# A change to a kernel

A Trainium2 kernel in raw Bass. Each change is traced through the code before it is run; then its result is given, and at the end why.

## The inputs

From the reference program:

~~~python
kernel_name = 'mk_gnn_preln_d1_gnn_r8_f48694'
_drawn_inputs = setup_inputs
def setup_inputs(seed: int=0):
    np.random.seed(seed)
    _w = jnp.asarray
    def _rec_inputs():
        import jax
        import jax.numpy as jnp
        _gk = jax.random.key(seed)
        x = -0.0003713 + 1 * jax.random.normal(jax.random.fold_in(_gk, 1), (12500, 128), jnp.float32)
        src = jax.random.randint(jax.random.fold_in(_gk, 2), (200000,), 0, 12500, jnp.int32)
        dst = jax.random.randint(jax.random.fold_in(_gk, 3), (200000,), 0, 12500, jnp.int32)
        _o = jnp.argsort(dst, stable=True)
        src = src[_o]
        dst = dst[_o]
        edge_attr_48 = -4.21973e-05 + 0.999841 * jax.random.normal(jax.random.fold_in(_gk, 11), (200000, 48), jnp.float32)
        return (x, src, dst, edge_attr_48)
    x, src, dst, edge_attr_48 = _rec_inputs()
    def _L0_gnn_setup():
        import jax, jax.numpy as jnp
        import numpy as np
        N_NODES = 12500
        N_EDGES = 200000
        NODE_DIM = 128
        EDGE_DIM = 48
        HID = 256
        OUT_DIM = 128
        IN_DIM = NODE_DIM + EDGE_DIM
        key = jax.random.key(seed)
        ks = jax.random.split(key, 10)
        def glorot(k, fan_in, fan_out):
            s = (6.0 / (fan_in + fan_out)) ** 0.5
            return jax.random.uniform(k, (fan_in, fan_out), jnp.float32, -s, s)
        return {'x': jax.random.normal(ks[0], (N_NODES, NODE_DIM), jnp.float32), 'edge_attr': jax.random.normal(ks[1], (N_EDGES, EDGE_DIM), jnp.float32), 'edge_index': jax.random.randint(ks[2], (2, N_EDGES), 0, N_NODES, jnp.int64), 'W1': glorot(ks[3], IN_DIM, HID), 'b1': jnp.zeros((HID,), jnp.float32), 'W2': glorot(ks[4], HID, HID), 'b2': jnp.zeros((HID,), jnp.float32), 'W3': glorot(ks[5], HID, OUT_DIM), 'b3': jnp.zeros((OUT_DIM,), jnp.float32)}
    _L0_gnn_all = _L0_gnn_setup()
    _L0_gnn_in = {k: v for k, v in _L0_gnn_all.items() if k in ('W1', 'b1', 'W2', 'b2', 'W3', 'b3')}
    del _L0_gnn_all
    return {'x': x, 'src': src, 'dst': dst, 'edge_attr_48': edge_attr_48, 'L0_gnn_W1': _L0_gnn_in['W1'], 'L0_gnn_b1': _L0_gnn_in['b1'], 'L0_gnn_W2': _L0_gnn_in['W2'], 'L0_gnn_b2': _L0_gnn_in['b2'], 'L0_gnn_W3': _L0_gnn_in['W3'], 'L0_gnn_b3': _L0_gnn_in['b3']}
def setup_inputs(seed=0):
    import zlib
    import numpy as np
    out = dict(_drawn_inputs(seed))
    spreads = {'L0_gnn_b1': (0.0, 0.273), 'L0_gnn_b2': (0.0, 0.1), 'L0_gnn_b3': (0.0, 0.1)}
    factors = {}
    for name, (base, spread) in spreads.items():
        noise = np.random.default_rng([zlib.crc32(name.encode()), seed]).standard_normal(out[name].shape)
        drawn = base * np.exp(spread * noise) if base else spread * noise
        out[name] = jnp.asarray(drawn.astype(out[name].dtype))
    for name, factor in factors.items():
        out[name] = (out[name] * factor).astype(out[name].dtype)
    return out
~~~

## The kernel

This version passes the check below. Parts that the changes do not touch are left out, as marked.

~~~python
from contextlib import ExitStack
import concourse.bass as bass
from concourse import mybir
ALU = mybir.AluOpType
ACT = mybir.ActivationFunctionType
AX = mybir.AxisListType
F32 = mybir.dt.float32
F32R = mybir.dt.float32r
I32 = mybir.dt.int32
def gnn_kernel(nc, x, dst, edge_attr, W1, b1, W2, b2, W3, b3, out):
    N, D = x.shape
    E, ED = edge_attr.shape
    HID = W1.shape[1]
    P = 128
    M = HID // P
    EPS = 1e-5
    PER = 4
    GROUP = P * PER
    NG = -(-E // GROUP)
    TAIL_P = (E - (NG - 1) * GROUP) // PER
    NPG = GROUP * N // E
    GPT = 14
    HALF = GPT // 2
    TILE = NPG * GPT
    TP = TILE // PER
    NT = -(-N // TILE)
    LAST_P = (N - (NT - 1) * TILE) // PER
    BANK = 512
    OVER = BANK - TILE
    WINDOW = 42
    REACH = (WINDOW - 1) / 2
    EARLY = 3
    SLACK = EARLY * NPG
    ROWS = 4
    FULL_ROWS = NG // P
    LAST_G = NG - FULL_ROWS * P
    FAR = float(1 << 20)
# ... lines 38 to 40 left out
    SLOT = 8
    STAGED = HALF * WINDOW
    SHIFT = EARLY + 1
    NB = NT + 1
# ... lines 45 to 52 stand in the diff
        if not isinstance(b, int):
            return g0, 0, HALF, HALF
# ... lines 55 to 59 left out
    with ExitStack() as ctx:
        def sb(name, shape, dt=F32):
            return ctx.enter_context(nc.sbuf_tensor(name, shape, dt))
        def ps(name, shape, dt=F32):
            return ctx.enter_context(nc.psum_tensor(name, shape, dt))
        def sem(name):
            return ctx.enter_context(nc.semaphore(name))
# ... lines 67 to 76 left out
        zeros = sb("zeros", [P, 1])
        silu_try = sb("silu_try", [P, 1])
        ident = sb("ident", [P, P])
# ... lines 80 to 83 left out
        dst_rows = sb("dst_rows", [P, ROWS, GROUP], I32)
        rel_rows = sb("rel_rows", [P, ROWS, GROUP])
        farthest = sb("farthest", [P, ROWS])
        centre_i = sb("centre_i", [P, ROWS], I32)
# ... lines 88 to 96 stand in the diff
        any_invalid = sb("any_invalid", [1, 1], I32)
# ... lines 98 to 106 stand in the diff
        stats = sb("stats", [P, PER, 6])
        meanvar = sb("meanvar", [P, 2, PER, 2])
# ... lines 109 to 111 left out
        xn = sb("xn", [P, 2, PER, D])
# ... lines 113 to 117 left out
        h = sb("h", [P, 2 * M, TILE])
        h1, h2 = h[:, 0:M], h[:, M:2 * M]
# ... lines 120 to 125 stand in the diff
        w1x_in = load_w[:, M * HID:(M + 1) * HID]
        w1e_in = load_w[0:ROW2 + ED, (M + 1) * HID:(M + 2) * HID]
        gen_rel = h[:, :, :].rearrange("p m n -> p (m n)")[:, 0:NG * PER].rearrange(
            "p (g j) -> p g j", j=PER)
        tile_cols = xn[:, 1].rearrange("p q d -> p (q d)")[:, 0:TILE]
# ... lines 131 to 147 stand in the diff
        s_const = sem("const_loaded")
        s_first = sem("first_dst_loaded")
        s_dst0 = sem("first_dst_rows_loaded")
        s_dst = sem("dst_loaded")
        s_pool_const = sem("pool_const")
        s_pool_zero = sem("pool_zero")
        s_idx = sem("index_step")
        s_small0 = sem("first_offsets_placed")
        s_small0T = sem("first_offsets_transposed")
        s_off0 = sem("first_offsets_ready")
# ... lines 158 to 164 stand in the diff
        s_gen_relT = sem("general_transposed")
        s_gen_raw = sem("general_edges_loaded")
        s_gen_onehot = sem("general_onehot")
        s_gen_sum = sem("general_summed")
# ... lines 169 to 178 stand in the diff
        s_agg = sem("agg_ready")
        s_agg_hi = sem("agg_hi_ready")
# ... lines 181 to 183 left out
        s_carried = sem("overhang_carried")
        s_x = [sem(f"x_loaded{k}") for k in range(XSLOTS)]
        s_stats = sem("stats_ready")
# ... lines 187 to 192 left out
        s_begun = sem("z3_written_whole")
# ... lines 194 to 207 left out
        def wait(eng, s, count):
            if isinstance(count, int) and count <= 0:
                return
            eng.wait_ge(s, count)
# ... lines 212 to 227 left out
        def has(i, lag, count):
            return not isinstance(i, int) or 0 <= i - lag < count
# ... lines 230 to 234 left out
        def _(sp):
# ... lines 236 to 286 left out
            for a in (0, ROW2):
                sp.dma_start(w1e_in[a:a + ED, :], W1[D:D + ED, :]).then_inc(s_weights, 16)
            load_edges(1, 1, 1)
            sp.dma_start(b1c[:, :], b1.rearrange("(m p) -> p m", p=P), allow_slow_non_contiguous=True).then_inc(s_const, 16)
            sp.dma_start(b2c[:, :], b2.rearrange("(m p) -> p m", p=P), allow_slow_non_contiguous=True).then_inc(s_const, 16)
            sp.dma_start(b3r[:, :], b3.rearrange("(r n) -> r n", r=1).broadcast_to([P, D])).then_inc(s_const, 16)
            sp.dma_start(w3[:, :, :], W3.rearrange("(m p) n -> p m n", p=P)).then_inc(s_const, 16)
            load_x(1, 1)
            for t in (2, 3):
                for half in range(2):
# ... lines 297 to 302 stand in the diff
                                 edge_attr[bass.ds(gr * GROUP, rows * PER), :].rearrange(
                                     "(p j) d -> p (j d)", j=PER)).then_inc(s_gen_raw, 16)
                load(0, P)
                with sp.Fori(1, NG - 1) as gr:
                    sp.wait_ge(s_gen_sum, gr * NT)
                    load(gr, P)
                sp.wait_ge(s_gen_sum, (NG - 1) * NT)
# ... lines 310 to 321 left out
            sp.wait_ge(s_stored[0], 16 * (NT // 2))
            sp.wait_ge(s_stored[1], 16 * (NT // 2 + 3))
        WEIGHTS, CONSTS = 16 * 4, 16 * 4
        @block.gpsimd
        def _(pool):
            pool.iota(window_i[:, :], pattern=[[1, WINDOW]], base=0, channel_multiplier=0).then_inc(s_pool_const, 1)
            pool.iota(centre_i[:, :], pattern=[[NPG * P, ROWS]], base=0,
# ... lines 329 to 334 stand in the diff
            pool.memset(one[:, :], 1.0).then_inc(s_pool_const, 1)
            pool.memset(minus_half[:, :], -0.5).then_inc(s_pool_const, 1)
            pool.memset(agg_hilo[:, :].bitcast(F32), 0.0).then_inc(s_pool_zero, 1)
# ... lines 338 to 343 stand in the diff
                wait(pool, s_xn, i - 1)
                wait(pool, s_nmr, i - 1)
                pool.tensor_tensor(rstd[0:np_, parity], vareps[0:np_, :], minus_half[0:np_, :],
                                   ALU.pow).then_inc(s_rstd, 1)
# ... lines 348 to 360 stand in the diff
            def step(i, turn):
                parity = turn % 2
                if has(i, 0, NT):
                    nodes = nodes_of(i)
# ... lines 365 to 377 stand in the diff
        def _(act):
            def clear_bank(k):
                act.activation(agg_ps[0:ED, k, :], zeros[0:ED, :].broadcast_to([ED, BANK]),
# ... lines 381 to 390 stand in the diff
                act.activation(rel[:, c * P:c * P + n, :], rows_turned(c).rearrange("p j r -> p r j"),
                               ACT.Copy).then_inc(s_rel, 1)
            def stage_sums(t, parity):
                act.wait_ge(s_summed, t + 1)
                if not isinstance(t, int) or t > 1:
                    act.wait_ge(s_added, added(t - 1))
# ... lines 397 to 410 stand in the diff
                           ACT.Copy).then_inc(s_w_hi, 1)
            act.activation(w1x_hi[:, :], w1x_in, ACT.Copy).then_inc(s_w_hi, 1)
            act.wait_ge(s_pool_zero, 3)
            for a in (0, ROW2):
                act.activation(w1e_hi[a:a + ED, :], w1e_in[a:a + ED, :], ACT.Copy).then_inc(s_w_hi, 1)
            def normalize(i, turn):
                np_ = nodes_p(i)
                parity = turn % 2
                act.wait_ge(s_x[turn], 16 * slot_turn(i, turn, XSLOTS) + (16 if np_ != TP else 0))
# ... lines 420 to 422 left out
                for q in range(PER):
                    ln = act.activation(xn[0:np_, parity, q, :], x_t[0:np_, turn, q, :], ACT.Identity,
                                        bias=nmr[0:np_, parity, q:q + 1], scale=rstd[0:np_, parity, q:q + 1])
                ln.then_inc(s_xn, 1)
            def relu(t):
                n = PER * nodes_p(t)
                act.wait_ge(s_tp, t + 1)
                wait(act, s_z1, M * t)
                act.activation(hT_hi[:, 0:n], tp[:, 0:n], ACT.Relu).then_inc(s_hT, 1)
# ... lines 432 to 442 left out
            def activate2(t, m):
# ... lines 444 to 450 left out
                act.activation(h2[:, m, 0:n], z[:, m, 0:n], ACT.Silu,
                               bias=b2c[:, m:m + 1]).then_inc(s_h2, 1)
            def activate1(t):
                n = PER * nodes_p(t)
                for m in range(M):
                    act.wait_ge(s_z1, M * t + m + 1)
                    wait(act, s_h1_lo, M * (t - 1) + m + 1)
                    act.activation(h1[:, m, 0:n], z[:, m, 0:n], ACT.Silu,
                                   bias=b1c[:, m:m + 1]).then_inc(s_h1, 1)
                    act.wait_ge(s_h1, M * t + m + 1)
                    wait(act, s_z2, M * t)
# ... lines 462 to 472 stand in the diff
                    seed_b3(i - 2)
                if has(i, 2, NT):
# ... lines 475 to 486 left out
                if has(i, 0, NT) and not (isinstance(i, int) and i == NT - 1):
# ... lines 488 to 494 stand in the diff
        @block.vector
        def _(dve):
            links = [0]
            def link(*together):
                links[0] += len(together)
                for ins in together:
                    ins.then_inc(s_idx, 1)
                dve.wait_ge(s_idx, links[0])
            link(*[dve.memset(tile[:, :], 0) for tile in (g["base"], farthest)])
            dve.wait_ge(s_pool_const, 2)
            link(dve.tensor_scalar(window[:, :], window_i[:, :], -REACH, None, ALU.add),
                 dve.tensor_copy(g["centre"][:, :], centre_i[:, :]))
            link(dve.tensor_scalar(g["tilet"][:, :], g["centre"][:, :], 0.5 - TILE / 2, 1.0 / TILE,
                                   ALU.add, ALU.mult))
            link(dve.tensor_scalar(g["tile"][:, :], g["tilet"][:, :], MAGIC, -MAGIC, ALU.add, ALU.add))
# ... lines 510 to 516 stand in the diff
                                   ALU.mult, ALU.add),
                 dve.tensor_scalar(g["if_behind"][:, :], g["parity"][:, :], -2.0 * BANK, float(BANK - TILE),
                                   ALU.mult, ALU.add),
                 dve.scalar_tensor_tensor(g["at_centre"][:, :], g["parity"][:, :], float(BANK), g["in_tile"][:, :],
                                          ALU.mult, ALU.add))
            row_sets = ((P, slice(0, FULL_ROWS)), (LAST_G, slice(FULL_ROWS, ROWS)))
# ... lines 523 to 546 stand in the diff
                 dve.scalar_tensor_tensor(g["ok3"][:, :], g["base"][:, :], 0.0, g["ok2"][:, :],
# ... lines 548 to 560 stand in the diff
                wait(dve, s_eps, i)
                wait(dve, s_nmr, i - 1)
                for q in range(PER):
                    st = dve.bn_stats(stats[0:np_, q, :], x_t[0:np_, turn, q, :])
                st.then_inc(s_stats, 1)
            def aggregate_stats(i, parity):
                np_ = nodes_p(i)
                for q in range(PER):
                    mv = dve.bn_aggr(meanvar[0:np_, parity, q, :], stats[0:np_, q, :])
                mv.then_inc(s_mv, 1)
                dve.wait_ge(s_mv, i + 1)
                wait(dve, s_rstd, i)
                dve.tensor_scalar(vareps[0:np_, :], meanvar[0:np_, parity, :, 1], EPS, None,
                                  ALU.add).then_inc(s_eps, 1)
            def shift_of_norm(i, parity):
                np_ = nodes_p(i)
                dve.wait_ge(s_rstd, i + 1)
                wait(dve, s_xn, i - 1)
                dve.scalar_tensor_tensor(nmr[0:np_, parity], meanvar[0:np_, parity, :, 0], -1.0,
                                         rstd[0:np_, parity], ALU.mult, ALU.mult).then_inc(s_nmr, 1)
            def onehot_of(i, parity, half):
                g0, at, n, _ = groups_of(i, half)
# ... lines 583 to 587 left out
            def make_onehot(i, parity, half):
                wait(dve, s_summed, i - 1)
# ... lines 590 to 602 stand in the diff
                at, n = first % HALF - (SHIFT if b == 0 and first < HALF else 0), last - first
                into = row[:, b * SLOT:(b + many) * SLOT].rearrange("p (b k) -> p b k", k=SLOT)[:, :, at:at + n]
# ... lines 605 to 608 left out
            assert 0 < REST0 < HALF
            offsets_into(direct_row, place_row, 0, SHIFT, HALF)
# ... lines 611 to 639 stand in the diff
            offsets_into(direct_row, place_row, NT, 0, NG + SHIFT - NT * GPT)
            offsets_into(staged_row, node_row, FULL0, HALF, GPT, NT - FULL0)
# ... lines 642 to 663 stand in the diff
                                              rows_turned(c, gen_row_banks).rearrange("p j r -> p r j"))
# ... lines 665 to 680 stand in the diff
                    dve.tensor_copy(gen_cols[:, :], gen_rel[:, bass.ds(gr, 1), :].rearrange(
                        "p g j -> p (g j)")).then_inc(s_gen_chain, 1)
                    with dve.Fori(0, NT) as n:
                        dve.wait_ge(s_gen_chain, gr * (2 * NT + 1) + 2 * n + 1 + before)
# ... lines 685 to 689 left out
                        into = agg_carry[0:ED, bass.ds(n * TILE, TILE)]
                        dve.tensor_tensor(into, z3[0:ED, :, :].rearrange("p q d -> p (q d)")[:, 0:TILE], into,
                                          ALU.add).then_inc(s_gen_chain, 1)
                        dve.wait_ge(s_gen_onehot, gr * NT + n + 1)
                        dve.tensor_scalar(gen_cols[:, :], gen_cols[:, :], -float(TILE), None,
                                          ALU.add).then_inc(s_gen_chain, 1)
                    dve.wait_ge(s_gen_chain, gr * (2 * NT + 1) + 2 * NT + 1 + before)
# ... lines 697 to 699 left out
            def carry_over(t, parity):
# ... lines 701 to 708 stand in the diff
                                  agg_carry[:, bass.ds(t * TILE, n)], ALU.add).then_inc(s_agg, 1)
                if has(t, 0, NT - 1):
                    over = agg_carry[:, bass.ds((t + 1) * TILE, OVER)]
                    dve.tensor_tensor(over, agg_ps[0:ED, parity, TILE:BANK], over,
                                      ALU.add).then_inc(s_carried, 1)
            def agg_lo(t):
                n = PER * nodes_p(t)
                dve.wait_ge(s_agg_hi, t + 1)
                dve.tensor_tensor(agg_hilo[ROW2:ROW2 + ED, 0:n], agg[:, 0:n], agg_hilo[0:ED, 0:n].bitcast(F32),
                                  ALU.subtract).then_inc(s_agg_lo, 1)
            def relu_lo(t):
                n = PER * nodes_p(t)
                dve.wait_ge(s_hT, t + 1)
                wait(dve, s_z1, M * t)
                dve.scalar_tensor_tensor(hT_lo[:, 0:n], tp[:, 0:n], 0.0, hT_hi[:, 0:n].bitcast(F32),
                                         ALU.max, ALU.subtract).then_inc(s_hT_lo, 1)
            def h1_lo_part(t, m):
                n = PER * nodes_p(t)
                dve.wait_ge(s_h1_hi, M * t + m + 1)
                wait(dve, s_z2, M * t)
                dve.tensor_tensor(h1_lo[:, m, 0:n], h1[:, m, 0:n], h1_hi[:, m, 0:n].bitcast(F32),
                                  ALU.subtract).then_inc(s_h1_lo, 1)
            def add_x(t, turn):
                np_ = nodes_p(t)
                parity = turn % 2
                dve.wait_ge(s_xn, t + 1)
                wait(dve, s_out, t - 1)
                dve.scalar_tensor_tensor(resid[0:np_, parity].rearrange("p q d -> p (q d)"),
                                         xn[0:np_, parity].rearrange("p q d -> p (q d)"), 0.0,
                                         x_t[0:np_, turn].rearrange("p q d -> p (q d)"),
                                         ALU.max, ALU.add).then_inc(s_plain, 1)
            def finish(t, parity):
# ... lines 741 to 744 left out
                if isinstance(t, int) and t == NT - 1:
                    half = PER // 2
                    dve.tensor_tensor(out_t[0:np_, parity, 0:half], z3[0:np_, 0:half, :], resid[0:np_, parity, 0:half],
                                      ALU.add).then_inc(s_out, 1)
                    dve.wait_ge(s_z3, t + 2)
                    dve.tensor_tensor(out_t[0:np_, parity, half:PER], z3_end[0:np_], resid[0:np_, parity, half:PER],
                                      ALU.add).then_inc(s_out, 1)
                    return
                dve.tensor_tensor(out_t[0:np_, parity], z3[0:np_, :, :], resid[0:np_, parity],
# ... lines 754 to 777 stand in the diff
                if has(i, -2, NT):
                    make_onehot(i + 2, parity, 1)
# ... lines 780 to 785 left out
                if isinstance(i, int) and i == NT - 2:
                    shift_of_norm(i + 1, 1 - parity)
# ... lines 788 to 822 stand in the diff
                        pe.wait_ge(s_gen_onehot, gr * NT + n + 1)
# ... lines 824 to 835 left out
            def offsets_of(b):
# ... lines 837 to 851 stand in the diff
                        slot = 2 * parity + half
                        pe.wait_ge(s_edges[slot], 16 * slot_turn(b, parity) + (16 if full < n else 0))
                        pe.wait_ge(s_onehot, 2 * b + half + 1)
                for at in range(HALF):
                    for j in range(PER):
                        for half in range(2):
# ... lines 858 to 861 left out
                            into = onehot[0:rows, 2 * parity + half, at * PER + j, :]
# ... lines 863 to 870 left out
            def transposes(t, parity):
# ... lines 872 to 874 left out
                for q in range(PER):
                    tr = pe.transpose(tp[:, q * np_:(q + 1) * np_], xn[0:np_, parity, q, :],
# ... lines 877 to 915 left out
            def layer3(t):
# ... lines 917 to 920 left out
                for q in range(PER):
                    into = z3_end[:, q - PER // 2, :] if last and q >= PER // 2 else z3[:, q, :]
# ... lines 923 to 928 left out
            def step(i, turn):
                parity = turn % 2
                if has(i, 2, NT):
                    offsets = layer2(i - 2, i + 1 if has(i, -1, NB) else None)
                elif has(i, -1, NB):
# ... lines 934 to 953 stand in the diff
            pe.wait_ge(s_rel, ROWS)
# ... lines 955 to 957 left out
            for c in range(FULL_ROWS):
                pe.matmul(invalid_sum[:, 0:1], g["invalid"][:, c:c + 1], one[:, :],
# ... lines 960 to 968 stand in the diff
    import numpy as _np
# ... lines 970 to 982 left out
~~~

## The check

Each version is built for the chip and then run in the instruction-level simulator with its race detector on. The run must end, and the outputs must be finite and agree with the reference within bounds. A version can fail by a data race, a semaphore race, a deadlock, NaN or inf, wrong values, a read of memory that it has not written, or a refusal by the build. The simulator fills memory that was never written with NaN and refuses most reads of bytes that still belong to an earlier tile.

## Change 1, to the kernel above

~~~diff
--- before.py
+++ after.py
@@ -45,8 +45,11 @@
     assert EARLY + SHIFT == HALF and NG + SHIFT > NT * GPT and NG + SHIFT <= NT * GPT + HALF
     assert WINDOW <= OVER and FULL_ROWS == ROWS - 1
     LOOP, PE_LOOP = (4, 20, 4), (2, 26, 2)
+    LATE_ZEROS = LOOP[0] - 1
     XSLOTS = 4
-    WARM0, WARM1 = 10, 6
+    WARM0, WARM1 = 3, 6
+    DUMP = 2 * BANK
+    NODES = NT * TILE + OVER
     STEPS = NT + 3
     def groups_of(b, half):
         g0 = b * GPT - SHIFT + half * HALF
@@ -88,9 +91,9 @@
         first_i = sb("first_i", [P, ROWS], I32)
         g = {n: sb("g_" + n, [P, ROWS]) for n in (
             "base", "middle", "minus_middle", "centre", "tilet", "tile", "tile_half", "pair", "parity",
-            "begin", "in_tile", "at_centre", "other", "if_before", "if_behind", "from_centre",
-            "drift", "place", "before", "behind", "moved1", "moved2", "moved3", "ok1", "ok2", "ok3",
-            "valid", "invalid", "far", "chosen", "placed", "shift", "kept", "node")}
+            "begin", "in_tile", "at_centre", "if_before", "if_behind", "from_dump", "from_far_node",
+            "drift", "place", "before", "behind", "moved2", "moved3", "ok1", "ok2", "ok3",
+            "valid", "invalid", "chosen", "placed", "kept", "node")}
         rel = sb("rel", [P, NG, PER])
         direct_row = sb("direct_row", [1, NB * SLOT], I32)
         staged_row = sb("staged_row", [1, NB * SLOT], I32)
@@ -98,9 +101,11 @@
         raw = sb("raw", [P, 4, HALF, PER, ED])
         onehot = sb("onehot", [P, 4, HALF * PER, WINDOW])
         staged = sb("staged", [ED, 2, HALF, WINDOW])
-        agg_carry = sb("agg_carry", [ED, NT * TILE + OVER])
+        agg_carry = sb("agg_carry", [ED, NODES + WINDOW])
         POOL_ZEROS = 2 * TILE
-        ACT_ZEROS = (POOL_ZEROS, 14 * TILE, 25 * TILE, NT * TILE + OVER)
+        COPIED, COPIES = 6 * TILE, 3
+        ZEROED = 4 * TILE
+        assert ZEROED + (COPIES + 1) * COPIED == NT * TILE and LOOP[0] * TILE == ZEROED
         gen_onehot = onehot[:, 2:4].rearrange("p s e w -> p (s e w)")[:, 0:PER * TILE].rearrange(
             "p (j n) -> p j n", j=PER)
         x_t = sb("x_t", [P, XSLOTS, PER, D])
@@ -120,6 +125,7 @@
         h1_hi = sb("h1_hi", [P, M, TILE], F32R)
         h1_lo = sb("h1_lo", [P, M, TILE], F32R)
         ones = resid[:, 1, 0, :]
+        nil = xn[:, 1, 0, :]
         out_t = sb("out_t", [P, 2, PER, D])
         load_w = out_t[:, :, :, :].rearrange("p k q d -> p (k q d)")
         w2_in = load_w[:, 0:M * HID].rearrange("p (m n) -> p m n", m=M)
@@ -131,17 +137,18 @@
         tile_i = resid[:, 1].rearrange("p q d -> p (q d)")[:, 0:TILE].bitcast(I32)
         gen_raw = resid[:, 0].rearrange("p q d -> p (q d)")[:, 0:PER * ED].rearrange("p (j d) -> p j d", j=PER)
         gen_cols = sb("gen_cols", [P, PER])
-        agg_ps = ps("agg_ps", [P, 2, BANK])
+        agg_ps = ps("agg_ps", [P, 3, BANK])
         tp = ps("tp", [P, BANK])
-        stage = ps("stage", [P, BANK])
+        nodes_ps = ps("nodes_ps", [P, BANK])
         z = ps("z", [P, M, BANK])
         z3 = ps("z3", [P, PER, D])
+        stage = agg_ps[:, 2, :]
         z3_end = z[:, 0, 0:PER // 2 * D].rearrange("p (q d) -> p q d", d=D)
         row_banks = (z[:, 0, :], z[:, 1, :], z3[:, :, :].rearrange("p q d -> p (q d)"), tp)
         gen_row_banks = row_banks[0:FULL_ROWS] + (stage,)
         invalid_sum = z[0:1, 1, 500:502]
         place_row = z3[0:1, :, :].rearrange("p q d -> p (q d)")
-        node_row = stage[0:1, :]
+        node_row = nodes_ps[0:1, :]
         def rows_turned(c, banks=row_banks):
             return banks[c][:, 0:PER * (P if c < FULL_ROWS else LAST_G)].rearrange("p (j r) -> p j r", j=PER)
         s_weights = sem("weights_loaded")
@@ -158,7 +165,8 @@
         s_small = sem("small_ready")
         s_smallT = sem("small_transposed")
         s_off = sem("offsets_ready")
-        s_relrow = sem("rel_rows_ready")
+        s_relrow = sem("first_rel_rows_ready")
+        s_relrows = sem("other_rel_rows_ready")
         s_relT = sem("rel_transposed")
         s_rel = sem("rel_ready")
         s_gen_rows = sem("general_rows")
@@ -169,10 +177,10 @@
         s_gen_chain = sem("general_chain")
         s_carry0 = sem("carry_zeroed")
         s_carry0_act = sem("carry_zeroed_by_act")
+        s_carry0_dma = sem("carry_zeroed_by_dma")
         s_edges = [sem(f"edges_loaded{k}") for k in range(4)]
         s_onehot = sem("onehot_ready")
         s_summed = sem("batch_summed")
-        s_stage_clear = sem("stage_clear")
         s_staged = sem("sums_staged")
         s_added = sem("staged_group_added")
         s_clear = sem("bank_clear")
@@ -297,6 +305,10 @@
                     load_edges(t, t % 2, half)
                 if t == 2:
                     load_x(2, 2)
+            zeros_to = agg_carry[:, ZEROED:ZEROED + COPIES * COPIED].rearrange("d (c n) -> d c n", c=COPIES)
+            sp.wait_ge(s_carry0_act, 1)
+            for c in range(COPIES):
+                sp.dma_start(zeros_to[:, c, :], agg_carry[:, ZEROED + COPIES * COPIED:NT * TILE]).then_inc(s_carry0_dma, 16)
             def general_loads():
                 def load(gr, rows):
                     sp.dma_start(gen_raw[0:rows].rearrange("p j d -> p (j d)"),
@@ -329,6 +341,7 @@
                       channel_multiplier=NPG).then_inc(s_pool_const, 1)
             pool.memset(zeros[:, :], 0.0).then_inc(s_pool_const, 1)
             pool.memset(ones, 1.0).then_inc(s_pool_const, 1)
+            pool.memset(nil, 0.0).then_inc(s_pool_const, 1)
             pool.wait_ge(s_pool_const, 4)
             pool.affine_select(out=ident[:, :], in_=ones, compare_op=ALU.is_equal, fill=0.0, base=0,
                                pattern=[[-1, P]], channel_multiplier=1).then_inc(s_pool_const, 1)
@@ -338,6 +351,9 @@
             pool.memset(w1e_hi[:, :].bitcast(F32), 0.0).then_inc(s_pool_zero, 1)
             pool.memset(w1e_lo[:, :].bitcast(F32), 0.0).then_inc(s_pool_zero, 1)
             pool.memset(agg_carry[:, 0:POOL_ZEROS], 0.0).then_inc(s_carry0, 1)
+            pool.memset(agg_carry[:, NODES:NODES + WINDOW], 0.0).then_inc(s_carry0, 1)
+            pool.wait_ge(s_pool_const, 8)
+            pool.iota(tile_i[:, :], pattern=[[1, TILE]], base=0, channel_multiplier=0).then_inc(s_pool_zero, 1)
             def rstd_of(i, parity):
                 np_ = nodes_p(i)
                 pool.wait_ge(s_eps, i + 1)
@@ -348,13 +364,15 @@
             def nodes_of(b):
                 _, nodes = nc.values_load_multi_w_load_instructions(
                     staged_row[0:1, bass.ds(b * SLOT, HALF)], engines=[mybir.EngineType.Pool],
-                    min_val=0, max_val=NT * TILE + OVER - WINDOW,
+                    min_val=0, max_val=NODES,
                     skip_runtime_bounds_check_because="a valid group's first node is a node, else it is the centre")
                 return nodes
-            def add_staged(b, parity, nodes):
+            def add_staged(b, parity, nodes, which=range(HALF)):
                 pool.wait_ge(s_staged, b + 1)
                 wait(pool, s_carried, b)
-                for n in range(HALF):
+                if isinstance(b, int) and b == LATE_ZEROS:
+                    pool.wait_ge(s_carry0_dma, 16 * COPIES)
+                for n in which:
                     wait(pool, s_added, added(b, n))
                     into = agg_carry[:, bass.ds(nodes[n], WINDOW)]
                     pool.tensor_tensor(into, staged[:, parity, n, :], into, ALU.add).then_inc(s_added, 1)
@@ -365,13 +383,12 @@
                     add_staged(i, parity, nodes)
                 if has(i, -1, NT):
                     rstd_of(i + 1, 1 - parity)
-            pool.wait_ge(s_pool_const, 7)
             pool.wait_ge(s_off0, 1)
             nodes = nodes_of(0)
-            pool.wait_ge(s_carry0, 1)
-            add_staged(0, 0, nodes)
+            pool.wait_ge(s_carry0, 2)
+            add_staged(0, 0, nodes, range(0, EARLY))
             rstd_of(0, 0)
-            pool.iota(tile_i[:, :], pattern=[[1, TILE]], base=0, channel_multiplier=0).then_inc(s_pool_zero, 1)
+            add_staged(0, 0, nodes, range(EARLY, HALF))
             rstd_of(1, 1)
             pipeline(pool, step)
         @block.scalar
@@ -381,10 +398,13 @@
                                ACT.Copy).then_inc(s_clear, 1)
             act.wait_ge(s_pool_const, 3)
             act.activation(silu_try[:, :], zeros[:, :], ACT.Silu)
-            def clear_carry(k):
-                a, b = ACT_ZEROS[k:k + 2]
+            def clear_carry(a, b):
                 act.activation(agg_carry[:, a:b], zeros[0:ED, :].broadcast_to([ED, b - a]),
                                ACT.Copy).then_inc(s_carry0_act, 1)
+            def rows_of(c):
+                r = P if c < FULL_ROWS else LAST_G
+                act.activation(rel_rows[0:r, c, :], dst_rows[0:r, c, :], ACT.Identity,
+                               bias=g["minus_middle"][0:r, c:c + 1]).then_inc(s_relrows, 1)
             def rel_of(c):
                 n = P if c < FULL_ROWS else LAST_G
                 act.wait_ge(s_relT, c + 1)
@@ -397,14 +417,15 @@
                 act.activation(staged[:, parity].rearrange("d k w -> d (k w)"),
                                stage[ROW2:ROW2 + ED, 0:STAGED],
                                ACT.Copy).then_inc(s_staged, 1)
-            act.activation(stage[:, :], zeros[:, :].broadcast_to([P, BANK]), ACT.Copy).then_inc(s_stage_clear, 1)
-            for k in range(2):
-                clear_bank(k)
-            clear_carry(0)
+            clear_carry(ZEROED + COPIES * COPIED, NODES)
             rel_of(0)
-            clear_carry(1)
+            act.wait_ge(s_dst, 64)
+            for c in range(1, ROWS):
+                rows_of(c)
+            clear_carry(POOL_ZEROS, ZEROED)
+            rel_of(1)
             stage_sums(0, 0)
-            for c in range(1, ROWS):
+            for c in range(2, ROWS):
                 rel_of(c)
             act.wait_ge(s_weights, WEIGHTS)
             act.activation(w2_hi[:, :, :].rearrange("p m n -> p (m n)"), w2_in.rearrange("p m n -> p (m n)"),
@@ -462,11 +483,14 @@
                     act.activation(h1_hi[:, m, 0:n], h1[:, m, 0:n], ACT.Copy).then_inc(s_h1_hi, 1)
             def step(i, turn):
                 parity = turn % 2
+                first = isinstance(i, int) and i == 1
+                if first:
+                    relu(0)
                 if has(i, 1, NT):
                     split_agg(i - 1)
-                if has(i, 0, NT) and not (isinstance(i, int) and i == 1):
+                if has(i, 0, NT) and not first:
                     stage_sums(i, parity)
-                if has(i, 1, NT):
+                if has(i, 1, NT) and not first:
                     relu(i - 1)
                 last = isinstance(i, int) and i >= NT - 1
                 if last and i == NT + 1:
@@ -488,7 +512,6 @@
                     normalize(i, turn)
                 if isinstance(i, int) and i == NT - 2:
                     normalize(i + 1, (turn + 1) % XSLOTS)
-            clear_carry(2)
             normalize(0, 0)
             stage_sums(1, 1)
             pipeline(act, step)
@@ -510,7 +533,8 @@
             link(dve.tensor_scalar(g["tile_half"][:, :], g["tile"][:, :], 0.5, -0.25, ALU.mult, ALU.add),
                  dve.tensor_scalar(g["begin"][:, :], g["tile"][:, :], float(TILE), None, ALU.mult))
             link(dve.tensor_scalar(g["pair"][:, :], g["tile_half"][:, :], MAGIC, -MAGIC, ALU.add, ALU.add),
-                 dve.tensor_tensor(g["in_tile"][:, :], g["centre"][:, :], g["begin"][:, :], ALU.subtract))
+                 dve.scalar_tensor_tensor(g["in_tile"][:, :], g["centre"][:, :], -float(DUMP), g["begin"][:, :],
+                                          ALU.add, ALU.subtract))
             link(dve.scalar_tensor_tensor(g["parity"][:, :], g["pair"][:, :], -2.0, g["tile"][:, :],
                                           ALU.mult, ALU.add))
             link(dve.tensor_scalar(g["if_before"][:, :], g["parity"][:, :], -2.0 * BANK, float(BANK + TILE),
@@ -523,24 +547,25 @@
             dve.wait_ge(s_first, 48)
             link(*[dve.tensor_copy(g["base"][0:r, c], first_i[0:r, c]) for r, c in row_sets])
             link(dve.tensor_scalar(g["middle"][:, :], g["base"][:, :], REACH, None, ALU.add),
+                 dve.tensor_scalar(g["minus_middle"][:, :], g["base"][:, :], -1.0, -REACH, ALU.mult, ALU.add),
                  dve.tensor_tensor(g["drift"][:, :], g["base"][:, :], g["centre"][:, :], ALU.subtract),
                  dve.tensor_tensor(g["place"][:, :], g["base"][:, :], g["begin"][:, :], ALU.subtract))
-            def rows_of(c):
-                r = P if c < FULL_ROWS else LAST_G
-                dve.tensor_scalar(rel_rows[0:r, c, :], dst_rows[0:r, c, :], g["middle"][0:r, c:c + 1], None,
-                                  ALU.subtract).then_inc(s_relrow, 1)
             def reduce_of(r, c):
                 return dve.tensor_reduce(farthest[0:r, c], rel_rows[0:r, c, :], AX.X, ALU.max,
                                          apply_absolute_value=True)
             dve.wait_ge(s_dst0, 16)
-            link(dve.tensor_scalar(rel_rows[:, 0, :], dst_rows[:, 0, :], g["middle"][:, 0:1], None, ALU.subtract),
-                 dve.scalar_tensor_tensor(g["before"][:, :], g["place"][:, :], 0.0, g["if_before"][:, :],
+            dve.tensor_scalar(rel_rows[:, 0, :], dst_rows[:, 0, :], g["middle"][:, 0:1], None,
+                              ALU.subtract).then_inc(s_relrow, 1)
+            link(dve.scalar_tensor_tensor(g["before"][:, :], g["place"][:, :], 0.0, g["if_before"][:, :],
                                           ALU.is_lt, ALU.mult),
                  dve.scalar_tensor_tensor(g["behind"][:, :], g["place"][:, :], float(TILE), g["if_behind"][:, :],
                                           ALU.is_ge, ALU.mult),
-                 dve.tensor_scalar(g["ok1"][:, :], g["drift"][:, :], -float(SLACK), None, ALU.is_ge))
+                 dve.tensor_scalar(g["ok1"][:, :], g["drift"][:, :], -float(SLACK), None, ALU.is_ge),
+                 dve.tensor_tensor(g["from_dump"][:, :], g["drift"][:, :], g["at_centre"][:, :], ALU.add),
+                 dve.tensor_scalar(g["from_far_node"][:, :], g["base"][:, :], -float(NODES), None, ALU.add))
+            dve.wait_ge(s_relrow, 1)
             link(reduce_of(P, slice(0, 1)),
-                 dve.tensor_tensor(g["moved2"][:, :], g["drift"][:, :], g["before"][:, :], ALU.add),
+                 dve.tensor_tensor(g["moved2"][:, :], g["from_dump"][:, :], g["before"][:, :], ALU.add),
                  dve.scalar_tensor_tensor(g["ok2"][:, :], g["drift"][:, :], float(SLACK), g["ok1"][:, :],
                                           ALU.is_le, ALU.mult))
             link(dve.tensor_tensor(g["moved3"][:, :], g["moved2"][:, :], g["behind"][:, :], ALU.add),
@@ -548,13 +573,10 @@
                                           ALU.is_ge, ALU.mult))
             link(dve.scalar_tensor_tensor(g["valid"][:, 0:1], farthest[:, 0:1], REACH, g["ok3"][:, 0:1],
                                           ALU.is_le, ALU.mult))
-            dve.scalar_tensor_tensor(g["node"][:, 0:1], g["drift"][:, 0:1], g["valid"][:, 0:1],
-                                     g["centre"][:, 0:1], ALU.mult, ALU.add).then_inc(s_small0, 1)
-            dve.scalar_tensor_tensor(g["placed"][:, 0:1], g["moved3"][:, 0:1], g["valid"][:, 0:1],
-                                     g["at_centre"][:, 0:1], ALU.mult, ALU.add).then_inc(s_small0, 1)
-            link(dve.tensor_scalar(g["far"][:, 0:1], g["valid"][:, 0:1], -FAR, FAR, ALU.mult, ALU.add))
-            dve.tensor_scalar(rel_rows[:, 0, :], rel_rows[:, 0, :], g["far"][:, 0:1], None,
-                              ALU.add).then_inc(s_relrow, 1)
+            dve.tensor_scalar(g["node"][:, 0:1], g["from_far_node"][:, 0:1], g["valid"][:, 0:1], float(NODES),
+                              ALU.mult, ALU.add).then_inc(s_small0, 1)
+            dve.tensor_scalar(g["placed"][:, 0:1], g["moved3"][:, 0:1], g["valid"][:, 0:1], float(DUMP),
+                              ALU.mult, ALU.add).then_inc(s_small0, 1)
             def load_stats(i, turn):
                 np_ = nodes_p(i)
                 dve.wait_ge(s_x[turn], 16 * slot_turn(i, turn, XSLOTS) + (16 if np_ != TP else 0))
@@ -590,13 +612,15 @@
                 onehot_of(i, parity, half).then_inc(s_onehot, 1)
             def weights_lo():
                 dve.wait_ge(s_w_hi, 4)
-                dve.wait_ge(s_pool_zero, 4)
+                dve.wait_ge(s_pool_zero, 3)
                 for lo, whole, hi in (
                         (w2_lo[:, :, :].rearrange("p m n -> p (m n)"), w2_in.rearrange("p m n -> p (m n)"),
                          w2_hi[:, :, :].rearrange("p m n -> p (m n)")),
                         (w1x_lo[:, :], w1x_in, w1x_hi[:, :]),
                         (w1e_lo[0:ED, :], w1e_in[0:ED, :], w1e_hi[0:ED, :])):
                     dve.tensor_tensor(lo, whole, hi.bitcast(F32), ALU.subtract).then_inc(s_w_lo, 1)
+            dve.wait_ge(s_rel, 1)
+            make_onehot(0, 0, 0)
             dve.wait_ge(s_small0T, 1)
             def offsets_into(row, of, b, first, last, many=1):
                 g0 = b * GPT - SHIFT + first
@@ -611,29 +635,24 @@
             offsets_into(direct_row, place_row, 1, 0, HALF, FULL0 - 1)
             offsets_into(direct_row, place_row, FULL0, 0, REST0)
             offsets_into(staged_row, node_row, 0, HALF, GPT, FULL0).then_inc(s_off0, 1)
-            dve.wait_ge(s_rel, 1)
-            make_onehot(0, 0, 0)
             make_onehot(0, 0, 1)
-            dve.wait_ge(s_dst, 64)
-            for c in range(1, ROWS):
-                rows_of(c)
-            dve.wait_ge(s_relrow, ROWS)
+            dve.wait_ge(s_relrows, FULL_ROWS)
             link(reduce_of(P, slice(1, FULL_ROWS)), reduce_of(LAST_G, slice(FULL_ROWS, ROWS)))
             link(dve.scalar_tensor_tensor(g["valid"][:, 1:ROWS], farthest[:, 1:ROWS], REACH, g["ok3"][:, 1:ROWS],
                                           ALU.is_le, ALU.mult))
             link(dve.tensor_tensor(g["chosen"][:, 1:ROWS], g["moved3"][:, 1:ROWS], g["valid"][:, 1:ROWS], ALU.mult),
-                 dve.tensor_tensor(g["kept"][:, 1:ROWS], g["drift"][:, 1:ROWS], g["valid"][:, 1:ROWS], ALU.mult),
+                 dve.tensor_tensor(g["kept"][:, 1:ROWS], g["from_far_node"][:, 1:ROWS], g["valid"][:, 1:ROWS], ALU.mult),
                  dve.tensor_scalar(g["invalid"][:, :], g["valid"][:, :], -1.0, 1.0, ALU.mult, ALU.add))
-            dve.tensor_tensor(g["node"][:, 1:ROWS], g["kept"][:, 1:ROWS], g["centre"][:, 1:ROWS],
+            dve.tensor_scalar(g["node"][:, 1:ROWS], g["kept"][:, 1:ROWS], float(NODES), None,
                               ALU.add).then_inc(s_small, 1)
-            dve.tensor_tensor(g["placed"][:, 1:ROWS], g["chosen"][:, 1:ROWS], g["at_centre"][:, 1:ROWS],
+            dve.tensor_scalar(g["placed"][:, 1:ROWS], g["chosen"][:, 1:ROWS], float(DUMP), None,
                               ALU.add).then_inc(s_small, 1)
-            make_onehot(1, 1, 0)
             load_stats(0, 0)
             dve.wait_ge(s_stats, 1)
             aggregate_stats(0, 0)
+            make_onehot(1, 1, 0)
+            shift_of_norm(0, 0)
             make_onehot(1, 1, 1)
-            shift_of_norm(0, 0)
             dve.wait_ge(s_smallT, 1)
             offsets_into(direct_row, place_row, FULL0, REST0, HALF)
             offsets_into(direct_row, place_row, FULL0 + 1, 0, HALF, NT - 1 - FULL0)
@@ -642,22 +661,18 @@
             dve.tensor_reduce(any_invalid[:, :], invalid_sum, AX.X, ALU.max).then_inc(s_off, 1)
             weights_lo()
             dve.wait_ge(s_rel, ROWS)
-            make_onehot(2, 0, 0)
-            load_stats(1, 1)
-            dve.wait_ge(s_stats, 2)
-            aggregate_stats(1, 1)
             def general_path():
                 chain = [0]
                 def step_of(ins):
                     chain[0] += 1
                     ins.then_inc(s_gen_chain, 1)
                     dve.wait_ge(s_gen_chain, chain[0])
-                def turn(rounds, into, shift, sign):
+                def turn(into, shift):
                     for c in range(ROWS):
                         r = P if c < FULL_ROWS else LAST_G
                         dve.tensor_scalar(rel_rows[0:r, c, :], dst_rows[0:r, c, :], shift[0:r, c:c + 1], None,
-                                          sign).then_inc(s_gen_rows, 1)
-                    dve.wait_ge(s_gen_relT, ROWS * (rounds + 1))
+                                          ALU.add).then_inc(s_gen_rows, 1)
+                    dve.wait_ge(s_gen_relT, ROWS)
                     for c in range(ROWS):
                         r = P if c < FULL_ROWS else LAST_G
                         ins = dve.tensor_copy(into[:, c * P:c * P + r, :],
@@ -665,16 +680,13 @@
                     step_of(ins)
                 dve.wait_ge(s_relT, ROWS)
                 step_of(dve.tensor_scalar(g["ok1"][:, :], g["valid"][:, :], FAR, None, ALU.mult))
-                step_of(dve.scalar_tensor_tensor(g["shift"][:, :], g["invalid"][:, :], FAR, g["middle"][:, :],
-                                                 ALU.mult, ALU.add))
                 dve.wait_ge(s_pool_zero, 4)
                 step_of(dve.tensor_copy(tile_cols, tile_i))
-                dve.wait_ge(s_carry0, 1)
-                dve.wait_ge(s_carry0_act, len(ACT_ZEROS) - 1)
-                turn(0, gen_rel, g["ok1"], ALU.add)
-                dve.wait_ge(s_onehot, 5)
+                dve.wait_ge(s_carry0, 2)
+                dve.wait_ge(s_carry0_act, 2)
+                dve.wait_ge(s_carry0_dma, 16 * COPIES)
+                turn(gen_rel, g["ok1"])
                 dve.wait_ge(s_added, added(1))
-                turn(1, rel, g["shift"], ALU.subtract)
                 dve.wait_ge(s_summed, 2)
                 before = chain[0]
                 def group(gr):
@@ -701,8 +713,9 @@
                 n = PER * nodes_p(t)
                 dve.wait_ge(s_summed, t + 2)
                 dve.wait_ge(s_added, added(t + 1))
-                dve.wait_ge(s_carry0, 1)
-                dve.wait_ge(s_carry0_act, len(ACT_ZEROS) - 1)
+                dve.wait_ge(s_carry0_act, 2)
+                if isinstance(t, int) and t == LATE_ZEROS - 1:
+                    dve.wait_ge(s_carry0_dma, 16 * COPIES)
                 wait(dve, s_carried, t)
                 wait(dve, s_agg_lo, t)
                 dve.tensor_tensor(agg[:, 0:n], agg_ps[0:ED, parity, 0:n],
@@ -754,24 +767,38 @@
                                   ALU.add).then_inc(s_out, 1)
             def step(i, turn):
                 parity = turn % 2
-                first = isinstance(i, int) and i == 1
+                if isinstance(i, int) and i == 1:
+                    carry_over(0, 0)
+                    relu_lo(0)
+                    agg_lo(0)
+                    load_stats(1, 1)
+                    dve.wait_ge(s_stats, 2)
+                    aggregate_stats(1, 1)
+                    make_onehot(2, 0, 0)
+                    shift_of_norm(1, 1)
+                    make_onehot(2, 0, 1)
+                    h1_lo_part(0, 0)
+                    h1_lo_part(0, 1)
+                    add_x(0, 0)
+                    make_onehot(3, 1, 0)
+                    load_stats(2, 2)
+                    dve.wait_ge(s_stats, 3)
+                    make_onehot(3, 1, 1)
+                    aggregate_stats(2, 0)
+                    return
                 if has(i, 1, NT):
                     carry_over(i - 1, 1 - parity)
-                if has(i, -2, NB) and not first:
+                if has(i, -2, NB):
                     make_onehot(i + 2, parity, 0)
                 if has(i, 1, NT):
                     agg_lo(i - 1)
                     relu_lo(i - 1)
                 if has(i, 3, NT):
                     finish(i - 3, 1 - parity)
-                if first:
-                    make_onehot(2, 0, 1)
                 if has(i, 0, NT) and not (isinstance(i, int) and i == NT - 1):
                     shift_of_norm(i, parity)
                 if has(i, 1, NT):
                     add_x(i - 1, (turn - 1) % XSLOTS)
-                if first:
-                    make_onehot(3, 1, 0)
                 if has(i, -1, NT):
                     load_stats(i + 1, (turn + 1) % XSLOTS)
                     dve.wait_ge(s_stats, i + 2)
@@ -788,35 +815,38 @@
             pipeline(dve, step)
         @block.tensor
         def _(pe):
-            pe.wait_ge(s_pool_const, 6)
+            pe.wait_ge(s_pool_const, 7)
             n_groups = [P] * FULL_ROWS + [LAST_G]
             def turn_rows(c):
                 r = n_groups[c]
-                pe.wait_ge(s_relrow, c + 1)
+                if c == 0:
+                    pe.wait_ge(s_relrow, 1)
+                else:
+                    pe.wait_ge(s_relrows, c)
                 for j in range(PER):
                     tr = pe.transpose(rows_turned(c)[:, j, :],
                                       rel_rows[0:r, c, :].rearrange("r (p j) -> r j p", j=PER)[:, j, :],
                                       ident[0:r, 0:r])
                 tr.then_inc(s_relT, 1)
+            idents = ident[:, :].unsqueeze(1).broadcast_to([P, BANK // P, P])
+            for k in range(2):
+                pe.matmul(agg_ps[0:ED, k, :], nil[:, 0:ED], idents, start=True, stop=True)
+            pe.matmul(stage[0:ED, 0:P], nil[:, 0:ED], ident[:, :], start=True, stop=True)
             for _ in range(WARM0):
                 pe.matmul(tp[:, 0:P], ident[:, :], ident[:, :], start=True, stop=True)
+            turn_rows(0)
             pe.wait_ge(s_small0, 2)
-            pe.wait_ge(s_stage_clear, 1)
             pe.matmul(node_row[:, 0:P], g["node"][:, 0:1], ident[:, :], start=True, stop=True)
             pe.matmul(place_row[:, 0:P], g["placed"][:, 0:1], ident[:, :], start=True, stop=True).then_inc(s_small0T, 1)
-            turn_rows(0)
-            for k in range(WARM1):
-                pe.matmul(tp[:, 0:P], ident[:, :], ident[:, :], start=True, stop=True)
             def general_path():
                 pe.wait_ge(s_staged, 2)
-                for rounds in range(2):
-                    for c, r in enumerate(n_groups):
-                        pe.wait_ge(s_gen_rows, ROWS * rounds + c + 1)
-                        for j in range(PER):
-                            tr = pe.transpose(rows_turned(c, gen_row_banks)[:, j, :],
-                                              rel_rows[0:r, c, :].rearrange("r (p j) -> r j p", j=PER)[:, j, :],
-                                              ident[0:r, 0:r])
-                        tr.then_inc(s_gen_relT, 1)
+                for c, r in enumerate(n_groups):
+                    pe.wait_ge(s_gen_rows, c + 1)
+                    for j in range(PER):
+                        tr = pe.transpose(rows_turned(c, gen_row_banks)[:, j, :],
+                                          rel_rows[0:r, c, :].rearrange("r (p j) -> r j p", j=PER)[:, j, :],
+                                          ident[0:r, 0:r])
+                    tr.then_inc(s_gen_relT, 1)
                 def group(gr, rows):
                     with pe.Fori(0, NT) as n:
                         pe.wait_ge(s_gen_raw, (gr + 1) * 16)
@@ -837,15 +867,14 @@
                 first, last = batch_of(b)
                 _, offsets = nc.values_load_multi_w_load_instructions(
                     direct_row[0:1, bass.ds(b * SLOT, min(last, HALF) - first)], engines=[mybir.EngineType.PE],
-                    min_val=0, max_val=2 * BANK - WINDOW,
+                    min_val=0, max_val=DUMP,
                     skip_runtime_bounds_check_because="valid groups lie within SLACK of their tile")
                 return offsets
             banks = agg_ps[:, :, :].rearrange("p k n -> p (k n)")
-            pe.wait_ge(s_clear, 2)
             def sum_tile(b, parity, offsets):
                 first, last = batch_of(b)
                 wait(pe, s_staged, b)
-                wait(pe, s_clear, min(b + 1, NT) if isinstance(b, int) else b + 1)
+                wait(pe, s_clear, min(b - 1, NT - 2) if isinstance(b, int) else b - 1)
                 for half in range(2):
                     if half * HALF < last:
                         _, _, n, full = groups_of(b, half)
@@ -934,20 +963,17 @@
                     offsets = offsets_of(i + 1)
                 if has(i, 1, NT):
                     layer1(i - 1)
-                if isinstance(i, int) and i == 1:
-                    pe.matmul(z3[:, :, :], ident[:, :], ident[:, :].unsqueeze(1).broadcast_to([P, PER, P]),
-                              start=True, stop=True).then_inc(s_begun, 1)
                 if has(i, -1, NB):
                     sum_tile(i + 1, 1 - parity, offsets)
                 if has(i, 2, NT):
                     layer3(i - 2)
                 if has(i, 0, NT):
                     transposes(i, parity)
-            pe.wait_ge(s_stage_clear, 1)
             pe.wait_ge(s_off0, 1)
             offsets = offsets_of(0)
+            turn_rows(1)
             sum_tile(0, 0, offsets)
-            for c in range(1, ROWS):
+            for c in range(2, ROWS):
                 turn_rows(c)
             offsets = offsets_of(1)
             pe.wait_ge(s_small, 2)
@@ -960,9 +986,12 @@
                           start=(c == 0), stop=(c == FULL_ROWS - 1))
             pe.matmul(invalid_sum[:, 1:2], g["invalid"][0:LAST_G, FULL_ROWS:ROWS], one[0:LAST_G, :],
                       start=True, stop=True, skip_group_check=True).then_inc(s_smallT, 1)
+            for _ in range(WARM1):
+                pe.matmul(tp[:, 0:P], ident[:, :], ident[:, :], start=True, stop=True)
             sum_tile(1, 1, offsets)
             where_invalid(pe, mybir.EngineType.PE, general_path)
             transposes(0, 0)
+            pe.matmul(z3[:, :, :], ident[:, :], idents, start=True, stop=True).then_inc(s_begun, 1)
             pipeline(pe, step, PE_LOOP)
 _INS = ["x", "dst", "edge_attr_48", "L0_gnn_W1", "L0_gnn_b1", "L0_gnn_W2", "L0_gnn_b2", "L0_gnn_W3", "L0_gnn_b3"]
 def kernel(**inputs):
~~~

### Trace

1. The diff, hunk by hunk.
- Constants: P=128, NG=391, NPG=32, TILE=448, NT=28, OVER=64, HALF=7, WINDOW=42. New: LATE_ZEROS=3, DUMP=1024, NODES=12608, WARM0=3.
- `g` names change. `agg_carry` grows by 42 columns. ZEROED=1792, COPIED=2688, COPIES=3.
- `nil = xn[:, 1, 0, :]`. `agg_ps` takes 3 banks, `stage` is its third, `node_row` moves to `nodes_ps`.
- New semaphores `s_relrows` and `s_carry0_dma`; `s_stage_clear` is removed.
- SP: three SBUF-to-SBUF zero copies into `agg_carry`.
- Pool: `memset(nil)`, a dump-column memset, the `tile_i` iota moved earlier, `add_staged(0)` split.
- ACT: `rows_of` moves here, the first stage and bank clears go, `clear_carry` takes ranges, `relu(0)` moves.
- DVE: offsets aim at dumps, `minus_middle` is written, one-hots reordered, step 1 written out, general path cut to one round.
- PE: zeroing matmuls, `s_clear` counts, `turn_rows(1)` before `sum_tile(0)`, the `s_begun` matmul moved.

2. Assertions and PSUM space. 1792 + 4·2688 = 12544 = 28·448, and 4·448 = 1792, so both hold. Banks: `agg_ps` 3, `tp` 1, `nodes_ps` 1, `z` 2, `z3` 1, total 8, one more than before. The ps lines printed are consecutive, and 8 fits exactly.

3. Zeroing of `agg_carry`. Pool covers 0:896 and 12608:12650. ACT covers 9856:12608 first (`s_carry0_act`=1), then 896:1792 (=2). The DMAs copy 9856:12544 into 1792:9856 after `sp.wait_ge(s_carry0_act, 1)`. Coverage is complete. Does anything write the source while the DMAs read it? Those tiles start at 22, after Pool's wait at b=3 and DVE's at t=2. Does an early write reach the destination? `carry_over(2)` writes 1344:1408, and t=3 follows the wait made at t=2. Staged groups of batch b are 14b+3..14b+9; for b=2 group 37 lies near node 1184, at most 1184+96+42 = 1322 < 1792. Batch 1 reaches at most 736+138 = 874 < 896, so it stays inside Pool's zeros. Batch 2 needs ACT's second clear, and `wait(pool, s_carried, 2)` follows DVE's `s_carry0_act` ≥ 2. `carry_over` dropped its `s_carry0` wait, but `s_added` comes after Pool's `wait_ge(s_carry0, 2)`. This place is sound.

4. `s_pool_const` recount. Increments: window_i 1, centre_i 2, zeros 3, ones 4, nil 5, ident 6, one 7, minus_half 8. `pool.wait_ge(s_pool_const, 4)` is unchanged and now sits after five increments. Can nil's completion stand in for that of `ones`? The Trainium skill, "GPSIMD Engine Reference", gives a strict per-core order, with each core on its own 16 partitions. Both memsets span 128 partitions, so increments arrive in issue order and 4 still means `ones`. PE's 7 covers nil, ident and one. The iota over `resid[:, 1]` overwrites `ones`, and the wait for 8 includes the `affine_select` that reads it.

5. `s_pool_zero`. The increments are agg_hilo, w1e_hi, w1e_lo, then the iota as 4. `weights_lo` waits for 3 and the general path for 4; both counts match.

6. New reader of `g["minus_middle"]`. DVE writes it in the link after `s_first`. ACT's `rows_of(c)` reads it as bias after `rel_of(0)`, which waits `s_relT` ≥ 1. That needs PE's `turn_rows(0)`, which needs `s_relrow` ≥ 1, incremented by a DVE instruction issued after that link's `wait_ge(s_idx, ...)`. The chain orders it. `dst_rows` is covered by `act.wait_ge(s_dst, 64)`. The input is int32, which DVE converted before; the Trainium skill does not say whether ScalarE takes an int32 input, so a refusal here stays possible. `s_relrows` reaches 3 = FULL_ROWS, matching DVE's wait and PE's `c`.

7. `nil` in `xn[:, 1, 0, :]`. PE reads it in three matmuls at the start. The later writers are `normalize(1)` and the general path's `tile_cols`. Both follow waits on later PE increments (`s_relT`), and matmuls complete in order, so the reads are done.

8. Zeroing matmuls. Output `agg_ps[0:48, k, :]` is 512 columns, one bank each, with `start=True`, data 0 and bits set. The moving operand `idents` is the broadcast form already used for `z3`, 4×128. For `stage` only partitions 0:48, columns 0:128 are written. `stage_sums` reads `stage[ROW2:ROW2+48, 0:294]`, formerly pre-cleared by ACT. Is all of it written before the read? Batch 0 has staged groups 3..9, all seven, so each 42-column slot receives matmuls. Whether they start or accumulate is decided in lines 858 to 870, which are left out. One printed fact bears on it: `stage` is cleared only once in the old code, yet it is reused every batch, so the sums must overwrite per batch. That points to a first-matmul flag, and the read finds written bytes. The dump at offset 1024 is `stage[0:48, 0:42]`, inside the zeroed 128 columns.

9. Bank conflicts around `turn_rows(1)`. PE order: `turn_rows(0)` writes z bank 0, then `node_row` goes into `nodes_ps` and `place_row` into `z3`, then `turn_rows(1)` writes z bank 1. ACT's `rel_of(0)` reads z bank 0, which is a different bank. `turn_rows(2)` writes `z3`, where DVE read `place_row`; PE waited `s_off0` ≥ 1, raised by the last of those reads. `turn_rows(3)` writes `tp`, after PE's own warm-up. Since `node_row` left `stage`, DVE's reads of it share no bank with `sum_tile`'s writes.

10. WARM1 matmuls moved. They write `tp[:, 0:128]`, which holds row 3 until `rel_of(3)` reads it. They follow the unchanged `pe.wait_ge(s_rel, ROWS)`, printed before the `invalid_sum` matmuls. The read is complete by then.

11. The `s_begun` matmul into `z3`. It is now issued before the pipeline. DVE reads `place_row` in `z3` after `s_smallT`, up to the `s_off` increment. PE passes `where_invalid` first, which must load `any_invalid`, written with `then_inc(s_off, 1)` after those reads. Its body is left out; it cannot branch without that wait. In the general path DVE also reads `z3`; between its iterations PE waits for those reads through `pe.wait_ge(s_gen_onehot, gr * NT + n + 1)`, but the last read is followed by no such wait.

12. `s_clear`. Two initial increments are gone and every printed wait drops by 2: `b + 1` becomes `b - 1`, NT becomes NT−2. For b=0 and 1 the count is ≤ 0 and skipped; b=2 waits 1; b=28 waits 26. ACT's in-loop `clear_bank` is unchanged. Other waits on `s_clear` would be in left-out lines.

13. Deadlock at start. DVE `make_onehot(0,0,0)` needs `s_rel` 1, from ACT, from `turn_rows(0)`, from `s_relrow`; all are earlier. PE `turn_rows(1)` needs `s_relrows` 1, which depends only on `s_dst`. `rel_of(1)` precedes `stage_sums(0)` as `turn_rows(1)` precedes `sum_tile(0)`. DVE `shift_of_norm(0)` needs `rstd_of(0)`, behind Pool's three adds, behind `s_staged` 1, behind one-hots 0; none needs later DVE work. In step 1, `relu_lo(0)` needs ACT's `relu(0)`, now first; `agg_lo(0)` needs `split_agg(0)`, after `carry_over(0)`. `added(1)` covers batch 0. Pool's `rstd_of(1)` waits on `aggregate_stats(1)`, which comes after `carry_over(0)`; if `added(1)` meant batch 1's adds this would cycle, but `stage_sums` uses `added(t - 1)` for batch t−2. `add_x(0)` still precedes `finish(0)`. No cycle forms.

14. Values. For a valid group `placed` = drift + centre − begin − DUMP + parity·BANK + moves + DUMP, equal to the old value, and `node` = base. An invalid group goes to the dumps, so `rel` needs no FAR shift.

15. Weighing. No printed line gives a certain fault. The open points are the int32 input on ScalarE and the uncleared `stage` rows. The riskiest new access is ACT's read of `minus_middle`, closed by `act.wait_ge(s_relT, c + 1)` in `rel_of(0)`. The version is expected to pass.

Verdict before the run: it passes the check (chance of passing: 62 in 100).

### Result

The version passed the check.

## Why change 1 passed

A near version failed with a data race:

~~~text
RaceCondition: Single-core race (core 0)
WRITE(agg_carry) without proper synchronization with prior op READ(agg_carry) that updates carry_zeroed_by_dma to 48, but this WRITE only waited on carry_zeroed_by_dma >= 0. The prior op is SDMA packets on HWDGE queue of SP (qSPDynamicHW) engines 0,1,2,3,4,5,6,7,8,9,10,11,12,13,14,15 (#29 on engine 0).
Prior Instruction I-86 :  SP DMACopy out=[dt.float32@agg_carry_set+8960:[[12650, 48], [1, 2688]]] in=[dt.float32@agg_carry_set+896:[[12650, 48], [1, 2688]]] queue=qSPDynamicHW mode=Copy oob_is_err=True cce_op=AluOpType.bypass single_packet=False ant_dge_precooked=False  update:S[carry_zeroed_by_dma]+=16
[cut]
~~~

From that version to this one:

~~~diff
--- before.py
+++ after.py
@@ -48,5 +48,5 @@
     LATE_ZEROS = LOOP[0] - 1
     XSLOTS = 4
-    WARM0, WARM1 = 4, 6
+    WARM0, WARM1 = 3, 6
     DUMP = 2 * BANK
     NODES = NT * TILE + OVER
@@ -105,5 +105,6 @@
         POOL_ZEROS = 2 * TILE
         COPIED, COPIES = 6 * TILE, 3
-        ZEROED = POOL_ZEROS + COPIED
+        ZEROED = 4 * TILE
+        assert ZEROED + (COPIES + 1) * COPIED == NT * TILE and LOOP[0] * TILE == ZEROED
         gen_onehot = onehot[:, 2:4].rearrange("p s e w -> p (s e w)")[:, 0:PER * TILE].rearrange(
             "p (j n) -> p j n", j=PER)
@@ -308,5 +309,5 @@
             sp.wait_ge(s_carry0_act, 1)
             for c in range(COPIES):
-                sp.dma_start(zeros_to[:, c, :], agg_carry[:, POOL_ZEROS:ZEROED]).then_inc(s_carry0_dma, 16)
+                sp.dma_start(zeros_to[:, c, :], agg_carry[:, ZEROED + COPIES * COPIED:NT * TILE]).then_inc(s_carry0_dma, 16)
             def general_loads():
                 def load(gr, rows):
@@ -417,10 +418,10 @@
                                stage[ROW2:ROW2 + ED, 0:STAGED],
                                ACT.Copy).then_inc(s_staged, 1)
-            clear_carry(POOL_ZEROS, ZEROED)
+            clear_carry(ZEROED + COPIES * COPIED, NODES)
             rel_of(0)
             act.wait_ge(s_dst, 64)
             for c in range(1, ROWS):
                 rows_of(c)
-            clear_carry(ZEROED + COPIES * COPIED, NODES)
+            clear_carry(POOL_ZEROS, ZEROED)
             rel_of(1)
             stage_sums(0, 0)
@@ -831,4 +832,5 @@
             for k in range(2):
                 pe.matmul(agg_ps[0:ED, k, :], nil[:, 0:ED], idents, start=True, stop=True)
+            pe.matmul(stage[0:ED, 0:P], nil[:, 0:ED], ident[:, :], start=True, stop=True)
             for _ in range(WARM0):
                 pe.matmul(tp[:, 0:P], ident[:, :], ident[:, :], start=True, stop=True)
~~~

The most fragile place is the new zero copy, whose source and destination both lie in `agg_carry`. In the near version the source was `agg_carry[:, POOL_ZEROS:ZEROED]`, columns 896:3584; the message shows `+896` with 2688 elements read into `+8960`, the third copy (3584 + 2·2688). The first updates of that range come early. `carry_over(1)` writes `over` at 896:960, and Pool's adds for batch 2 start near column 992. Both precede the `s_carry0_dma` waits at t=2 and b=3, so they saw 0. The message does not name the writer; it is likely one of these two.

The rule comes from the message and the Trainium skill ("DMA: Bandwidth & Descriptors"): only the full completion count, here 48, says that a DMA is done.

This version reads `agg_carry[:, ZEROED + COPIES * COPIED:NT * TILE]`, 9856:12544. ACT clears it first, so `sp.wait_ge(s_carry0_act, 1)` covers it. With `ZEROED = 4 * TILE` = 1792, the adds made before the waits end by 1322: group 37 has centre 32·37 = 1184, plus 96 plus 42. Invalid groups go to 12608:12650, outside both ranges. All later writes follow `pool.wait_ge(s_carry0_dma, 16 * COPIES)`, or the DVE form of it in `carry_over` and the general path.

The trace in hindsight. Step 3 decided it: it tested writers of the DMA source and destination and closed both with the waits at b=3 and t=2. Two details are false without changing a conclusion. Step 9 says `s_off0` is raised by the last read of `place_row`, but it is raised by the read of `node_row` that DVE issues after those reads. Step 13 says `s_relrows` depends only on `s_dst`, but `rows_of` also stands behind `rel_of(0)` and its wait on `s_relT`, the order that step 6 relies on. Step 3 placed `carry_over(2)`, 1344:1408, without noting that it already follows the wait. Its node bounds take the centre as 32·g, which matches the iota's `base=0` and `channel_multiplier=NPG`; the bound of 1322 lies below 1792.

Steps 8, 11, 12 and 13 rested on left-out lines: the start flags of `sum_tile`, `where_invalid`, other `s_clear` waits and the meaning of `added`. The pass settles for the build and simulator that ScalarE's int32 input is accepted and that `stage_sums` read written bytes; on the chip, not run.

To carry over. When a DMA copies zeros from one part of an accumulator to another, list the first update of the source range as well as of the destination, and check that each comes after a wait for the DMA's full completion count.
